# A change to a kernel

A Trainium2 kernel in raw Bass. Each change is traced through the code before it is run; then its result is given, and at the end why.

## The inputs

The reference program's inputs, by name, type and shape:

~~~text
L0_attn_a_x: float32 [4, 1024, 128]
L0_attn_a_Wq: float32 [128, 128]
L0_attn_a_Wk: float32 [128, 128]
L0_attn_a_Wv: float32 [128, 128]
L0_attn_a_Wo: float32 [128, 128]
L0_attn_b_Wq: float32 [128, 128]
L0_attn_b_bq: float32 [128]
L0_attn_b_Wk: float32 [128, 128]
L0_attn_b_bk: float32 [128]
L0_attn_b_Wv: float32 [128, 128]
L0_attn_b_bv: float32 [128]
L0_attn_b_Wa: float32 [16, 128]
L0_attn_b_ba: float32 [16]
L0_attn_b_Wb: float32 [16, 128]
L0_attn_b_bb: float32 [16]
L0_attn_b_conv_q: float32 [128, 1, 4]
L0_attn_b_conv_k: float32 [128, 1, 4]
L0_attn_b_conv_v: float32 [128, 1, 4]
L0_attn_b_Wo: float32 [128, 128]
L0_attn_b_bo: float32 [128]
L0_ffn_gate_w: float32 [128, 8]
L0_ffn_w1: float32 [8, 128, 256]
L0_ffn_w2: float32 [8, 256, 128]
L0_ffn_w3: float32 [8, 128, 256]
~~~

## The kernel

This version passes the check below. Parts that the changes do not touch are left out, as marked.

~~~python
from contextlib import ExitStack
import concourse.bass as bass
from concourse import mybir
F32 = mybir.dt.float32
BF16 = mybir.dt.bfloat16
ALU = mybir.AluOpType
ACT = mybir.ActivationFunctionType
AX = mybir.AxisListType
P = 128
H = 16
D = P // H
B = 4
S = 1024
N = B * S
NT = N // P
TB = S // P
CH = 512
# ... lines 18 to 21 left out
NPART = 3
K1 = D + 1
R_ALL = NPART * NPART * K1
R_MAX = 96
R_END = R_MAX + NPART
GH = 4
NQ = H // GH
# ... lines 29 to 31 left out
class Count:
    def __init__(self, eng, sem, start=0):
        self.eng, self.sem, self.n = eng, sem, start
    def done(self, ins):
        ins.then_inc(self.sem, 1)
        self.n = self.n + 1
        self.eng.wait_ge(self.sem, self.n)
def wait_used(eng, sem, value):
    if not (isinstance(value, int) and value <= 0):
# ... lines 41 to 78 left out
def load_and_turn_weights(nc, g, ins):
    with ExitStack() as ctx:
# ... lines 81 to 96 left out
        s_chain = m.sem("chain")
# ... lines 98 to 147 left out
        def _(dve):
            chain = Count(dve, s_chain)
# ... lines 150 to 154 left out
            chain.done(dve.tensor_reduce(headsum[:, :, :], qk, AX.X, ALU.add))
            chain.done(dve.tensor_scalar(headmean[:, :, :], headsum[:, :, :], 1.0 / D, None, ALU.mult))
            chain.done(dve.tensor_tensor(g.wT[:, 0:2, :].rearrange("p w (d h) -> p w h d", h=H), qk,
                                         headmean[:, :, :].unsqueeze(3).to_broadcast([P, 2, H, D]), ALU.subtract))
# ... lines 159 to 163 left out
def bn_stats_of(nc, g, tile):
    if isinstance(tile, int):
# ... lines 166 to 169 left out
def layer_norm_scales(nc, g, phase):
    with ExitStack() as ctx:
# ... lines 172 to 179 left out
        s_chain = m.sem("chain")
# ... lines 181 to 185 left out
        def _(dve):
            dve.memset(eps[:, :], LN_EPS).then_inc(s_eps, 1)
            chain = Count(dve, s_chain)
            stats = g.stats
            dve.tensor_tensor(msum[:, :], stats[:, :, 1], stats[:, :, 4], ALU.add)
            chain.done(dve.tensor_tensor(mdiff[:, :], stats[:, :, 1], stats[:, :, 4], ALU.subtract))
            dve.tensor_tensor(m2[:, :], stats[:, :, 2], stats[:, :, 5], ALU.add)
            chain.done(dve.scalar_tensor_tensor(out=var[:, :], in0=mdiff[:, :], scalar=0.25 * P,
# ... lines 194 to 205 left out
def project_qkv(nc, g, scr):
    with ExitStack() as ctx:
# ... lines 208 to 210 left out
        parts = [m.sb(f"parts_{w}", [P, 2, NPART, CH], BF16) for w in "qk"]
        square = [m.sb(f"square_{w}", [P, 2, CH]) for w in "qk"]
        rest = [m.sb(f"rest_{w}", [P, 2, CH]) for w in "qk"]
        vparts = m.sb("vparts", [48, 2, NPART, CH], BF16)
# ... lines 215 to 252 left out
        def _(act):
# ... lines 254 to 261 left out
            def body(i, last):
                for p in range(2):
# ... lines 264 to 266 left out
                    for w in range(2):
# ... lines 268 to 270 left out
                        act.activation(parts[w][:, p, 0, :], ps_qk[w][p][:, :], ACT.Copy).then_inc(s_p1[w][p], 1)
                    for w in range(2):
                        act.wait_ge(s_r[w][p], i + 1)
                        act.activation(parts[w][:, p, 1, :], rest[w][:, p, :], ACT.Copy).then_inc(s_p2[w][p], 1)
                    act.wait_ge(s_var[p], i + 1)
                    act.activation(vparts[:, p, 0, :], ps_var[0:48, :], ACT.Copy).then_inc(s_v1[p], 1)
                    act.wait_ge(s_vr[p], i + 1)
                    act.activation(vparts[:, p, 1, :], vrest[:, p, :], ACT.Copy).then_inc(s_v2[p], 1)
            chunk_pairs(act, body)
        @block.tensor
        def _(pe):
            def turn(i, p):
                pe.wait_ge(s_xn[p], i + 1)
                wait_used(pe, s_xnT[1 - p], i + p)
                for t in range(CT):
                    mm = pe.transpose(ps_x[:, t * P:(t + 1) * P], xn[:, p, t, :], g.ident[:, :])
                mm.then_inc(s_turn[p], 1)
            turn(0, 0)
            def body(i, last):
                for p in range(2):
                    pe.wait_ge(s_xnT[p], i + 1)
                    for w in range(2):
                        wait_used(pe, s_r[w][p], i)
                        pe.matmul(ps_qk[w][p][:, :], g.wT[:, w, :], xnT[:, p, :], start=True,
                                  stop=True).then_inc(s_proj[w][p], 1)
                    wait_used(pe, s_vout[1 - p], i + p)
                    for t in range(CT):
                        mm = pe.matmul(ps_v[:, t * P:(t + 1) * P], xnT[:, p, t * P:(t + 1) * P], g.wT[:, 2, :],
                                       start=True, stop=True)
                    mm.then_inc(s_v[p], 1)
                    if not (last and p == 1):
                        turn(i + p, 1 - p)
                    wait_used(pe, s_vr[1 - p], i + p)
                    for w in range(2):
                        pe.wait_ge(s_sq[w][p], i + 1)
                        mm = pe.matmul(ps_var[0:48, :], g.varsel[:, w, :], square[w][:, p, :],
                                       start=(w == 0), stop=(w == 1))
                    mm.then_inc(s_var[p], 1)
            chunk_pairs(pe, body)
        @block.vector
        def _(dve):
            def take_turned(i, p):
                dve.wait_ge(s_turn[p], i + 1)
                wait_used(dve, s_v[p], i)
                dve.tensor_copy(xnT[:, p, :], ps_x[:, :]).then_inc(s_xnT[p], 1)
            dve.wait_ge(s_ones, 1)
            take_turned(0, 0)
            def body(i, last):
                for p in range(2):
                    for w in range(2):
                        dve.wait_ge(s_p1[w][p], i + 1)
                        dve.tensor_tensor(rest[w][:, p, :], ps_qk[w][p][:, :], parts[w][:, p, 0, :],
                                          ALU.subtract).then_inc(s_r[w][p], 1)
                    if not (last and p == 1):
                        take_turned(i + p, 1 - p)
                    dve.wait_ge(s_v[p], i + 1)
                    for t in range(CT):
                        ins = dve.tensor_copy(g.v1[:, bass.ds((2 * i + p) * CT + t, 1), :, 0:D],
                                              ps_v[:, t * P:(t + 1) * P].rearrange("p (h d) -> p h d", h=H))
                    ins.then_inc(s_vout[p], 1)
                    for w in range(2):
                        dve.wait_ge(s_p2[w][p], i + 1)
                        dve.tensor_tensor(parts[w][:, p, 2, :], rest[w][:, p, :], parts[w][:, p, 1, :],
                                          ALU.subtract).then_inc(s_p3[w][p], 1)
                    dve.wait_ge(s_v1[p], i + 1)
                    dve.tensor_tensor(vrest[:, p, :], ps_var[0:48, :], vparts[:, p, 0, :],
                                      ALU.subtract).then_inc(s_vr[p], 1)
                    dve.wait_ge(s_v2[p], i + 1)
                    dve.tensor_tensor(vparts[:, p, 2, :], vrest[:, p, :], vparts[:, p, 1, :],
                                      ALU.subtract).then_inc(s_v3[p], 1)
            chunk_pairs(dve, body)
        @block.sync
        def _(sp):
            def body(i):
                for p in range(2):
                    at = (2 * i + p) * CH
                    for w in range(2):
                        sp.wait_ge(s_p3[w][p], i + 1)
                        sp.dma_start(scr.terms[w][:, 0:D, :, bass.ds(at, CH)].rearrange("i d h t -> (d h) i t"),
                                     parts[w][:, p, :, :]).then_inc(s_out[p], 16)
                    sp.wait_ge(s_v3[p], i + 1)
                    for w in range(2):
                        sp.dma_start(scr.terms[w][:, D, :, bass.ds(at, CH)].rearrange("i h t -> h i t"),
                                     vparts[32 * w:32 * w + H, p, :, :]).then_inc(s_out[p], 16)
            repeat(sp, NC_ // 2, body)
            for p in range(2):
                sp.wait_ge(s_out[p], 16 * NDMA * (NC_ // 2))
# ... lines 358 to 363 stand in the diff
    with ExitStack() as ctx:
        m = Mem(nc, ctx, "att")
        q_op, k_op = g.q_op, g.k_op
        probs = m.sb("probs", [P, PROBS, CH])
        vq = m.sb("vq", [P, 2, TB, 64])
        negmax = m.sb("negmax", [P, 2, STEPS])
        nm_rows = m.sb("nm_rows", [STEPS, P])
        nm_rest = m.sb("nm_rest", [STEPS, P])
        nm_parts = m.sb("nm_parts", [STEPS, 2, NPART, P], BF16)
        acc_sb = m.sb("acc_sb", [P, 2, CH])
        rsum = m.sb("rsum", [P, 2, CT, GH])
        ps_max = m.ps("ps_max", [P, 2, S])
        ps_prob = m.ps("ps_prob", [P, 2, CH])
        ps_acc = m.ps("ps_acc", [P, CH])
        ps_misc = m.ps("ps_misc", [P, CH])
        comb = ps_misc[:, P:P + CT * GH * VW].rearrange("p (t g r) -> p t g r", t=CT, g=GH)
        s_clear = m.sem("cleared")
        s_load = m.sems("loaded", NQ)
        s_scored = m.sem("scored")
        s_maxed = m.sem("maxed")
        s_nmT = m.sem("negmax_turned")
        s_nmch = m.sem("negmax_chain")
        s_nmp = m.sem("negmax_parts")
        s_nmrow = m.sem("negmax_rows")
        s_prob = m.sem("prob_scored")
        s_exp = m.sem("exped")
        s_vq = m.sem("v_staged")
        s_pv = m.sem("pv")
        s_acc = m.sem("acc_copied")
        s_comb = m.sem("combined")
        s_rsum = m.sem("rsum")
        s_misc = m.sem("misc_read")
        last_b = B - 1
        def batches(eng, body):
            body(0, True, False)
            with eng.Fori(1, last_b) as b:
                body(b, False, False)
            body(last_b, False, True)
        def prev(b, s):
            return (b, s - 1) if s else (b - 1, NQ - 1)
        def nxt(b, s, k):
            return (b, s + k) if s + k < NQ else (b + 1, s + k - NQ)
        block = m.block()
        @block.gpsimd
        def _(pool):
            pool.memset(vq[:, :, :, :], 0.0).then_inc(s_clear, 1)
            pool.wait_ge(s_clear, 1)
            def body(b, first, last):
                for s in range(NQ):
                    if not (first and s == 0):
                        pool.wait_ge(s_vq, NQ * b + s)
                    if not (first and s < 2):
                        pool.wait_ge(s_pv, 4 * TB * (NQ * b + s - 1))
                    pool.tensor_copy(vq[:, s % 2, :, 0:GH * VW],
                                     g.v1[:, bass.ds(b * TB, TB), s * GH:(s + 1) * GH, :].rearrange(
                                         "p t g r -> p t (g r)")).then_inc(s_vq, 1)
            batches(pool, body)
        @block.sync
        def _(sp):
            def load(b, s):
                heads = slice(s * GH, (s + 1) * GH)
                tok = bass.ds(b * S, S)
                for i in range(NPART):
                    row = i * NPART * K1
                    sp.dma_start(k_op[s][row:row + NPART * K1, :, :],
                                 scr.terms[1][:, :, heads, tok].rearrange("j d h t -> (j d) h t")
                                 ).then_inc(s_load[s], 16)
                    for j in range(NPART):
                        sp.dma_start(q_op[s][row + j * K1:row + (j + 1) * K1, :, :],
                                     scr.terms[0][i, :, heads, tok]).then_inc(s_load[s], 16)
            def max_rows(u, s):
                sp.wait_ge(s_nmp, u + 1)
                for i in range(NPART):
                    sp.dma_start(q_op[s][R_MAX + i:R_MAX + i + 1, :, :].rearrange("o g t -> o (g t)"),
                                 nm_parts[:, s % 2, i, :]).then_inc(s_nmrow, 16)
            for s in range(NQ):
                load(0, s)
            max_rows(0, 0)
            def body(b, first, last):
                for s in range(NQ):
                    if not (last and s == NQ - 1):
                        max_rows(NQ * b + s + 1, (s + 1) % NQ)
                    if not last:
                        sp.wait_ge(s_prob, 2 * STEPS * (NQ * b + s + 1))
                        load(b + 1, s)
            batches(sp, body)
        LOADS = 16 * (NPART + NPART * NPART)
        @block.tensor
        def _(pe):
            def scores_for_max(b, s, a, k):
                u = NQ * b + s
                if k == 0:
                    if a == 0:
                        pe.wait_ge(s_load[s], LOADS * (b + 1))
                    if not (isinstance(b, int) and b == 0 and s == 0 and a < 2):
                        pe.wait_ge(s_maxed, STEPS * u + a - 1)
                h, qt = a // TB, a % TB
                mm = pe.matmul(ps_max[:, a % 2, k * CH:(k + 1) * CH], q_op[s][0:R_ALL, h, qt * P:(qt + 1) * P],
                               k_op[s][0:R_ALL, h, k * CH:(k + 1) * CH], start=True, stop=True)
                if k == 1:
                    mm.then_inc(s_scored, 1)
            def scores_for_prob(b, s, j):
                u = NQ * b + s
                half, kt, h = j // STEPS, j % STEPS // GH, j % GH
                if j == 0:
                    pe.wait_ge(s_nmrow, 16 * NPART * (u + 1))
                if not (isinstance(b, int) and b == 0 and s == 0 and j < 2):
                    pe.wait_ge(s_exp, 2 * STEPS * u + j - 1)
                pe.matmul(ps_prob[:, j % 2, :], k_op[s][0:R_END, h, kt * P:(kt + 1) * P],
                          q_op[s][0:R_END, h, half * CH:(half + 1) * CH], start=True,
                          stop=True).then_inc(s_prob, 1)
            def pv(b, s, v, part):
                u = NQ * b + s
                half, kt = v // TB, v % TB
                cols = slice(part * CH // 2, (part + 1) * CH // 2)
                if part == 0:
                    pe.wait_ge(s_exp, 2 * STEPS * u + GH * (v + 1))
                    if v == 0:
                        pe.wait_ge(s_vq, u + 1)
                    if kt == 0 and not (isinstance(b, int) and b == 0 and s == 0 and half == 0):
                        pe.wait_ge(s_acc, 2 * u + half)
                for h in range(GH):
                    mm = pe.matmul(ps_acc[32 * h:32 * h + 32, cols], vq[:, s % 2, kt, VW * h:VW * h + 32],
                                   probs[:, (GH * v + h) % PROBS, cols], start=(kt == 0 and part == 0),
                                   stop=(kt == TB - 1 and part == 1))
                mm.then_inc(s_pv, 1)
            def combine(b, s, half, last=False):
                u = NQ * b + s
                pe.wait_ge(s_acc, 2 * u + half + 1)
                pe.wait_ge(s_misc, 3 * u + 1 + 2 * half - last)
                for t in range(CT):
                    mm = pe.matmul(comb[:, t], acc_sb[:, half, t * P:(t + 1) * P],
                                   g.ident[:, :].rearrange("p (g r) -> p g r", g=GH)[:, :, 0:VW],
                                   start=True, stop=True)
                mm.then_inc(s_comb, 1)
            def turn_max(b, s):
                u = NQ * b + s
                pe.wait_ge(s_maxed, STEPS * (u + 1))
                if not (isinstance(b, int) and b == 0 and s == 0):
                    pe.wait_ge(s_misc, 3 * u - 1)
                pe.transpose(ps_misc[0:STEPS, 0:P], negmax[:, s % 2, :], g.ident[:, :]).then_inc(s_nmT, 1)
            for a in range(STEPS):
                for k in range(2):
                    scores_for_max(0, 0, a, k)
            turn_max(0, 0)
            for a in range(LEAD):
                for k in range(2):
                    scores_for_max(0, 1, a, k)
            def body(b, first, last):
                for s in range(NQ):
                    for i in range(STEPS):
                        a = i + LEAD
                        k, a = (1, a) if a < STEPS else (2, a - STEPS)
                        for half in range(2):
                            if not (last and s + k >= NQ):
                                scores_for_max(*nxt(b, s, k), a, half)
                            scores_for_prob(b, s, 2 * i + half)
                        w = i - PV_LAG
                        for w in (w - 1, w) if w % (2 * TB) == 1 else () if w % (2 * TB) == 0 else (w,):
                            if w >= 0:
                                pv(b, s, w // 2, w % 2)
                            elif not (first and s == 0):
                                pv(*prev(b, s), (w + STEPS) // 2, w % 2)
                        if i == PV_LAG + 1 and not (first and s == 0):
# ... lines 528 to 534 stand in the diff
                pv(last_b, NQ - 1, w // 2, w % 2)
            combine(last_b, NQ - 1, 1, last=True)
        @block.scalar
        def _(act):
            def copy_acc(b, s, half, part):
                u = NQ * b + s
                if part == 0:
                    act.wait_ge(s_pv, 4 * TB * u + 2 * TB * (half + 1))
                    if not (isinstance(b, int) and b == 0 and s == 0):
                        act.wait_ge(s_comb, 2 * u + half - 1)
                cols = slice(part * CH // 2, (part + 1) * CH // 2)
                ins = act.activation(acc_sb[:, half, cols], ps_acc[:, cols], ACT.Copy)
                if part == 1:
                    ins.then_inc(s_acc, 1)
            def body(b, first, last):
                for s in range(NQ):
                    u = NQ * b + s
                    for j in range(2 * STEPS):
                        if COPY_AT <= j <= COPY_AT + 1 and not (first and s == 0):
                            copy_acc(*prev(b, s), 1, j - COPY_AT)
                        if STEPS + COPY_AT <= j <= STEPS + COPY_AT + 1:
                            copy_acc(b, s, 0, j - STEPS - COPY_AT)
                        act.wait_ge(s_prob, 2 * STEPS * u + j + 1)
                        if j % GH == 0 and not (first and s == 0 and j < PROBS):
                            act.wait_ge(s_pv, 4 * TB * u + 2 * ((j - PROBS) // GH + 1))
                        act.activation(probs[:, j % PROBS, :], ps_prob[:, j % 2, :], ACT.Exp).then_inc(s_exp, 1)
            batches(act, body)
            for part in range(2):
                copy_acc(last_b, NQ - 1, 1, part)
        @block.vector
        def _(dve):
            def reduce_max(b, s, a):
                u = NQ * b + s
                dve.wait_ge(s_scored, STEPS * u + a + 1)
                if a == 0 and not (isinstance(b, int) and b == 0 and s < 2):
# ... lines 570 to 590 stand in the diff
                dve.reciprocal(rsum[:, half, :, :], comb[:, :, :, D]).then_inc(s_rsum, 1)
                dve.wait_ge(s_rsum, 2 * u + half + 1)
                for t in range(CT):
                    tile = b * TB + half * CT + t
                    out = g.o[:, bass.ds(tile, 1), s * GH * D:(s + 1) * GH * D].rearrange(
                        "p o (g d) -> p (o g) d", g=GH)
                    ins = dve.tensor_tensor(out, comb[:, t, :, 0:D],
                                            rsum[:, half, t, :].unsqueeze(2).to_broadcast([P, GH, D]), ALU.mult)
# ... lines 599 to 605 stand in the diff
                for s in range(NQ):
                    for i in range(STEPS):
                        a = i + LEAD
                        k, a = (1, a) if a < STEPS else (2, a - STEPS)
                        if not (last and s + k >= NQ):
                            reduce_max(*nxt(b, s, k), a)
                        if i == PV_LAG + 3 and not (first and s == 0):
# ... lines 613 to 620 stand in the diff
    with ExitStack() as ctx:
        m = Mem(nc, ctx, "oproj")
        stage = m.sb("stage", [P, 2, CT, P])
        oT = m.sb("oT", [P, 2, CH])
        ps_t = [m.ps(f"ps_t{p}", [P, CH]) for p in range(2)]
        ps_y = [m.ps(f"ps_y{p}", [P, CH]) for p in range(2)]
        s_st = m.sems("staged", 2)
        s_turn = m.sems("turned", 2)
        s_oT = m.sems("oT", 2)
        s_y = m.sems("y", 2)
        s_add = m.sems("added", 2)
        block = m.block()
        @block.scalar
        def _(act):
            def body(i):
                for p in range(2):
                    wait_used(act, s_turn[p], i)
                    act.activation(stage[:, p, :, :], g.o[:, bass.ds((2 * i + p) * CT, CT), :],
                                   ACT.Copy).then_inc(s_st[p], 1)
            repeat(act, NC_ // 2, body)
        @block.tensor
        def _(pe):
            def body(i):
                for p in range(2):
                    pe.wait_ge(s_st[p], i + 1)
                    wait_used(pe, s_oT[p], i)
                    for t in range(CT):
                        mm = pe.transpose(ps_t[p][:, t * P:(t + 1) * P], stage[:, p, t, :], g.ident[:, :])
                    mm.then_inc(s_turn[p], 1)
                    pe.wait_ge(s_oT[p], i + 1)
                    wait_used(pe, s_add[p], i)
                    for t in range(CT):
                        mm = pe.matmul(ps_y[p][:, t * P:(t + 1) * P], oT[:, p, t * P:(t + 1) * P],
                                       g.wT[:, 3, :], start=True, stop=True)
                    mm.then_inc(s_y[p], 1)
            repeat(pe, NC_ // 2, body)
        @block.vector
        def _(dve):
            def body(i):
                for p in range(2):
                    dve.wait_ge(s_turn[p], i + 1)
                    wait_used(dve, s_y[p], i)
                    dve.tensor_copy(oT[:, p, :], ps_t[p][:, :]).then_inc(s_oT[p], 1)
                for p in range(2):
                    dve.wait_ge(s_y[p], i + 1)
                    xc = g.x[:, bass.ds((2 * i + p) * CT, CT), :]
                    dve.tensor_tensor(xc, xc, ps_y[p][:, :].rearrange("p (t c) -> p t c", t=CT),
                                      ALU.add).then_inc(s_add[p], 1)
                    dve.wait_ge(s_add[p], i + 1)
                    for t in range(CT):
                        bn_stats_of(nc, g, (2 * i + p) * CT + t)
            repeat(dve, NC_ // 2, body)
def moe(nc, g, ins, phase, norm_next):
    with ExitStack() as ctx:
        m = Mem(nc, ctx, phase)
        w1, w3, w2 = g.w1, g.w3, g.w2
        gate = m.sb("gate", [P, MF, CH])
        hT = m.sb("hT", [P, 2, MF, CH])
        ps_1 = [m.ps(f"ps_1{i}", [P, CH]) for i in range(MF)]
        ps_3 = [m.ps(f"ps_3{i}", [P, CH]) for i in range(MF)]
        ps_y = [m.ps(f"ps_y{i}", [P, CT, P]) for i in range(2)]
        xn = m.sb("xn", [P, CT, P])
        xnc = m.sb("xnc", [P, CH])
        xnT = m.sb("xnT", [P, N])
        logits = m.sb("logits", [P, CT, E])
        route = m.sb("route", [P, NT, E])
        rank = m.sb("rank", [P, E])
        best = m.sb("best", [P, 2, CT])
        at = m.sb("at", [P, CT, E])
        index = m.sb("index", [P, 2, CT])
        hot = [m.sb(f"hot{i}", [P, CT, E]) for i in range(2)]
        left = m.sb("left", [P, CT, E])
        gap = m.sb("gap", [P, 2, CT])
        weight = m.sb("weight", [P, 2, CT])
        ps_t = m.ps("ps_t", [P, CH])
        ps_l = m.ps("ps_l", [P, CT, E])
        s_xn = m.sem("xn")
        s_turn = m.sem("turned")
        s_xnc = m.sem("xnc")
        s_copy = m.sem("xnT")
# ... lines 701 to 725 left out
        def _(pe):
# ... lines 727 to 759 left out
            def body(c, last):
                for e in range(E):
# ... lines 762 to 764 left out
                    elif not (isinstance(c, int) and c == 0):
# ... lines 766 to 805 left out
        def _(dve):
# ... lines 807 to 812 left out
            def find_best(c, i):
                src = (logits, left)[i]
                chain = Count(dve, s_chain, ROUTE * c + 6 * i)
# ... lines 816 to 819 left out
                chain.done(dve.tensor_reduce(best[:, i, :], src[:, :, :], AX.X, ALU.max))
                chain.done(dve.tensor_tensor(at[:, :, :], src[:, :, :], wide(best[:, i, :]), ALU.is_equal))
                chain.done(dve.tensor_tensor(at[:, :, :], at[:, :, :], ranks, ALU.mult))
                chain.done(dve.tensor_reduce(index[:, i, :], at[:, :, :], AX.X, ALU.max))
                chain.done(dve.tensor_tensor(hot[i][:, :, :], wide(index[:, i, :]), ranks, ALU.is_equal))
                if i == 0:
                    chain.done(dve.scalar_tensor_tensor(out=left[:, :, :], in0=hot[0][:, :, :], scalar=-3e38,
                                                        in1=logits[:, :, :], op0=ALU.mult, op1=ALU.add))
                else:
                    dve.tensor_tensor(gap[:, 0, :], best[:, 0, :], best[:, 1, :], ALU.subtract).then_inc(s_gap, 1)
                    dve.tensor_tensor(gap[:, 1, :], best[:, 1, :], best[:, 0, :], ALU.subtract).then_inc(s_gap, 1)
            def write_route(c):
                chain = Count(dve, s_chain, ROUTE * c + 11)
                dve.wait_ge(s_weight, c + 1)
                for i in range(2):
                    chain.done(dve.tensor_tensor(hot[i][:, :, :], hot[i][:, :, :], wide(weight[:, i, :]), ALU.mult))
                chain.done(dve.tensor_tensor(route[:, bass.ds(c * CT, CT), :], hot[0][:, :, :], hot[1][:, :, :],
# ... lines 837 to 845 left out
            def add(c, e):
# ... lines 847 to 849 left out
                for t in range(CT):
                    xt = g.x[:, bass.ds(c * CT + t, 1), :].rearrange("p o c -> p (o c)")
                    ins = dve.scalar_tensor_tensor(
# ... lines 853 to 865 left out
            def body(c, last):
                for e in range(E):
# ... lines 868 to 870 left out
                    elif not (isinstance(c, int) and c == 0):
# ... lines 872 to 891 left out
def project_conv(nc, g, scr, sumsq):
    with ExitStack() as ctx:
# ... lines 894 to 1019 left out
        def _(dve):
# ... lines 1021 to 1025 left out
            def convolve(b, w):
                dve.wait_ge(s_got, UNITS * b + HB * (w + 1))
                wait_used(dve, s_z[w], b)
                taps = Count(dve, s_tap, (K - 1) * (3 * b + w))
                taps.done(dve.tensor_scalar(y[:, w, :], u[:, w, 0:S], g.conv[:, w, 0:1], None, ALU.mult))
                for j in range(1, K):
                    ins = dve.scalar_tensor_tensor(out=y[:, w, :], in0=u[:, w, j:j + S],
                                                   scalar=g.conv[:, w, j:j + 1], in1=y[:, w, :],
                                                   op0=ALU.mult, op1=ALU.add)
                    if j < K - 1:
                        taps.done(ins)
# ... lines 1037 to 1041 left out
            def body(b, last):
# ... lines 1043 to 1046 left out
                if not (isinstance(b, int) and b == 0):
# ... lines 1048 to 1067 left out
def l2_norms(nc, g, scr, sumsq, q_scale):
    with ExitStack() as ctx:
# ... lines 1070 to 1072 left out
        rows = m.sb("rows", [NT, P])
        ps = m.ps("ps", [P, P])
        s_norm = m.sem("norm")
        s_chain = m.sem("chain")
        s_turn = m.sem("turned")
        s_rows = m.sem("rows")
# ... lines 1079 to 1084 left out
        def _(dve):
            chain = Count(dve, s_chain)
            dve.wait_ge(s_norm, 1)
            chain.done(dve.tensor_scalar(norm[:, :, :], norm[:, :, :], L2_EPS, None, ALU.add))
            chain.done(dve.reciprocal(inv[:, :, :], norm[:, :, :]))
            dve.tensor_copy(q_scale[:, :], inv[:, 0, :])
            dve.wait_ge(s_turn, 1)
            dve.tensor_copy(rows[:, :], ps[0:NT, :]).then_inc(s_rows, 1)
# ... lines 1093 to 1097 left out
        def _(sp):
            sp.wait_ge(s_rows, 1)
            sp.dma_start(scr.k_scale.rearrange("(t p) -> t p", p=P), rows[:, :]).then_inc(s_out, 16)
# ... lines 1101 to 1108 left out
def solve_and_scan(nc, g, scr, q, k_chan, a_chan):
    with ExitStack() as ctx:
# ... lines 1111 to 1133 left out
        s_chain = m.sem("chain")
# ... lines 1135 to 1205 left out
        def _(dve):
            chain = Count(dve, s_chain)
# ... lines 1208 to 1217 left out
            for t in range(1, L):
                chain.done(dve.tensor_tensor(dec[:, t, :, 0:t], dec[:, t - 1, :, 0:t],
                                             a3[:, :, t:t + 1].to_broadcast([P, LB, t]), ALU.mult))
            chain.done(dve.tensor_tensor(w3, dec[:, :, :, 0].rearrange("p t c -> p c t"),
# ... lines 1222 to 1224 left out
            chain.done(dve.scalar_tensor_tensor(out=k_scale[:, :], in0=whole[:, :], scalar=-1.0,
                                                in1=ab[:, 1, :], op0=ALU.mult, op1=ALU.mult))
            chain.done(dve.tensor_tensor(X[:, D:2 * D, :], k[:, :, :], lanes(k_scale[:, :], D), ALU.mult))
            for t in range(1, L):
                prod = part[:, 0:LB * t * D].rearrange("p (c i e) -> p c i e", c=LB, e=D)
                at_t = k4[:, :, :, t].rearrange("p e c -> p c e").unsqueeze(2).to_broadcast([P, LB, t, D])
                chain.done(dve.tensor_tensor(prod, k4[:, :, :, 0:t].rearrange("p e c i -> p c i e"), at_t,
                                             ALU.mult))
                Mt = M[:, t, :, 0:t]
                chain.done(dve.tensor_reduce(Mt, prod, AX.X, ALU.add))
                chain.done(dve.tensor_tensor(Mt, Mt, dec[:, t, :, 0:t], ALU.mult))
                chain.done(dve.tensor_tensor(Mt, Mt, b3[:, :, t:t + 1].to_broadcast([P, LB, t]), ALU.mult))
            for t in range(1, L):
                prod = part[:, 0:D * LB * t].rearrange("p (r c i) -> p r c i", r=D, c=LB)
                for rows in (slice(0, D), slice(D, 2 * D)):
                    chain.done(dve.tensor_tensor(prod, X4[:, rows, :, 0:t],
                                                 M[:, t, :, 0:t].unsqueeze(1).to_broadcast([P, D, LB, t]),
                                                 ALU.mult))
                    chain.done(dve.tensor_reduce(red[:, :, :], prod, AX.X, ALU.add))
                    chain.done(dve.tensor_tensor(X4[:, rows, :, t], X4[:, rows, :, t], red[:, :, :],
                                                 ALU.subtract))
# ... lines 1246 to 1248 left out
            def body(i):
                halves = [slice(r * R // 2, (r + 1) * R // 2) for r in range(2)]
                for p in range(2):
                    dve.wait_ge(s_win[p], 16 * LOADS * (i + 1))
                    for c in range(WB):
# ... lines 1254 to 1257 left out
                        for r, rows in enumerate(halves):
                            wait_used(dve, s_step[r], STEP * n)
                            dve.tensor_tensor(p1[:, c % 2, rows, :, 0:D],
                                              St[:, rows, :].unsqueeze(2).to_broadcast([P, R // 2, L, D]),
# ... lines 1262 to 1264 left out
                        for r, rows in enumerate(halves):
                            dve.wait_ge(s_step[r], STEP * n + 1)
                            dve.tensor_reduce(xv[:, p, rows, tok], p1[:, c % 2, rows, :, :], AX.X, ALU.add
                                              ).then_inc(s_step[r], 1)
                        for r, rows in enumerate(halves):
                            dve.wait_ge(s_step[r], STEP * n + 2)
                            dve.tensor_tensor(p2[:, rows, :, 0:L],
                                              xv[:, p, rows, tok].unsqueeze(2).to_broadcast([P, R // 2, D, L]),
# ... lines 1273 to 1275 left out
                        for r, rows in enumerate(halves):
                            dve.wait_ge(s_step[r], STEP * n + 3)
                            dve.tensor_reduce(St[:, rows, :], p2[:, rows, :, :], AX.X, ALU.add
# ... lines 1279 to 1281 left out
        def _(act):
            def body(i):
                for p in range(2):
                    act.wait_ge(s_win[p], 16 * LOADS * (i + 1))
                    for c in range(WB):
# ... lines 1287 to 1290 left out
                        if isinstance(n, int) and n == 0:
# ... lines 1292 to 1305 left out
def delta_out(nc, g, scr, q_scale, q, k, a):
    with ExitStack() as ctx:
# ... lines 1308 to 1352 left out
        def _(pe):
# ... lines 1354 to 1379 left out
            def body(b):
                before = not (isinstance(b, int) and b == 0)
                for e in range(D):
# ... lines 1383 to 1385 left out
                    elif before:
# ... lines 1387 to 1394 left out
        def _(dve):
# ... lines 1396 to 1414 left out
            def add(b):
                dve.wait_ge(s_y, b + 1)
                for t in range(TB):
                    xt = g.x[:, bass.ds(b * TB + t, 1), :].rearrange("p o c -> p (o c)")
                    ins = dve.scalar_tensor_tensor(out=xt, in0=ps_y[t // CT][:, t % CT, :],
# ... lines 1420 to 1425 left out
            def body(b):
                tok = bass.ds(b * S, S)
                spread_u(b, 0)
                for e in range(D):
# ... lines 1430 to 1438 left out
                    if e == 3 and not (isinstance(b, int) and b == 0):
# ... lines 1440 to 1459 left out
def build(nc, ins, out, stop=None):
    g, scr = Shared(), Shared()
    scr.terms = [nc.dram_tensor(f"terms_{w}", (NPART, K1, H, N), BF16, kind="Internal").ap() for w in "qk"]
# ... lines 1463 to 1467 left out
    with ExitStack() as ctx:
# ... lines 1469 to 1489 left out
        with ExitStack() as actx:
            ma = Mem(nc, actx, "a")
            g.o = ma.sb("o", [P, NT, P])
            with ExitStack() as vctx:
                mv = Mem(nc, vctx, "av")
                g.v1 = mv.sb("v1", [P, NT, H, VW])
                g.q_op = [mv.sb(f"q_op{s}", [P, GH, S], BF16) for s in range(NQ)]
                g.k_op = [mv.sb(f"k_op{s}", [P, GH, S], BF16) for s in range(NQ)]
# ... lines 1498 to 1526 left out
def kernel(**inputs):
# ... lines 1528 to 1531 left out
    arrays, ins = {}, {}
    for name in _INS:
        a = np.ascontiguousarray(inputs[_LAYERS[name[0]] + name[2:]])
        arrays[f"in_{name}"] = a
        ins[name] = nc.dram_tensor(f"in_{name}", a.shape, mybir.dt.from_np(a.dtype), kind="ExternalInput").ap()
# ... lines 1537 to 1540 left out
~~~

## The check

Each version is built for the chip and then run in the instruction-level simulator with its race detector on. The run must end, and the outputs must be finite and agree with the reference within bounds. A version can fail by a data race, a semaphore race, a deadlock, NaN or inf, wrong values, a read of memory that it has not written, or a refusal by the build. The simulator fills memory that was never written with NaN and refuses most reads of bytes that still belong to an earlier tile.

## Change 1, to the kernel above

~~~diff
--- before.py
+++ after.py
@@ -358,6 +358,7 @@
 LEAD = 8
 PV_LAG = 3
 COPY_AT = 2 * PV_LAG + 1
+SPLIT = 6
 PROBS = 16
 STEPS = GH * TB
 def attend(nc, g, scr):
@@ -528,7 +529,7 @@
                             combine(*prev(b, s), 1)
                         if i == STEPS // 2 + PV_LAG + 1:
                             combine(b, s, 0)
-                        if i == STEPS - LEAD + 1 and not (last and s == NQ - 1):
+                        if i == STEPS - LEAD and not (last and s == NQ - 1):
                             turn_max(*nxt(b, s, 1))
             batches(pe, body)
             for w in range(STEPS - PV_LAG, STEPS):
@@ -570,21 +571,27 @@
                     dve.wait_ge(s_nmT, u - 1)
                 dve.tensor_reduce(negmax[:, s % 2, a:a + 1], ps_max[:, a % 2, :], AX.X, ALU.max,
                                   negate=True).then_inc(s_maxed, 1)
-            def split_max(b, s):
+            def split_max(b, s, k):
                 u = NQ * b + s
-                dve.wait_ge(s_nmT, u + 1)
-                if not (isinstance(b, int) and b == 0 and s < 2):
-                    dve.wait_ge(s_nmrow, 16 * NPART * (u - 1))
-                chain = Count(dve, s_nmch, 4 * u)
                 rows, rest, parts = nm_rows[:, :], nm_rest[:, :], nm_parts[:, s % 2]
-                ins = dve.tensor_copy(rows, ps_misc[0:STEPS, 0:P])
-                ins.then_inc(s_misc, 1)
-                dve.wait_ge(s_misc, 1 if isinstance(u, int) and u == 0 else 3 * u)
-                chain.done(dve.tensor_copy(parts[:, 0, :], rows))
-                chain.done(dve.tensor_tensor(rest, rows, parts[:, 0, :], ALU.subtract))
-                chain.done(dve.tensor_copy(parts[:, 1, :], rest))
-                chain.done(dve.tensor_tensor(rows, rest, parts[:, 1, :], ALU.subtract))
-                dve.tensor_copy(parts[:, 2, :], rows).then_inc(s_nmp, 1)
+                if k == 0:
+                    dve.wait_ge(s_nmT, u + 1)
+                    if not (isinstance(b, int) and b == 0 and s < 2):
+                        dve.wait_ge(s_nmrow, 16 * NPART * (u - 1))
+                    dve.tensor_copy(rows, ps_misc[0:STEPS, 0:P]).then_inc(s_misc, 1)
+                elif k == 1:
+                    dve.wait_ge(s_misc, 1 if isinstance(u, int) and u == 0 else 3 * u)
+                    dve.tensor_copy(parts[:, 0, :], rows).then_inc(s_nmch, 1)
+                elif k < SPLIT:
+                    dve.wait_ge(s_nmch, 4 * u + k - 1)
+                    if k == 2:
+                        dve.tensor_tensor(rest, rows, parts[:, 0, :], ALU.subtract).then_inc(s_nmch, 1)
+                    elif k == 3:
+                        dve.tensor_copy(parts[:, 1, :], rest).then_inc(s_nmch, 1)
+                    elif k == 4:
+                        dve.tensor_tensor(rows, rest, parts[:, 1, :], ALU.subtract).then_inc(s_nmch, 1)
+                    else:
+                        dve.tensor_copy(parts[:, 2, :], rows).then_inc(s_nmp, 1)
             def normalise(b, s, half):
                 u = NQ * b + s
                 dve.wait_ge(s_comb, 2 * u + half + 1)
@@ -599,7 +606,8 @@
                 ins.then_inc(s_misc, 1)
             for a in range(STEPS):
                 reduce_max(0, 0, a)
-            split_max(0, 0)
+            for k in range(SPLIT):
+                split_max(0, 0, k)
             for a in range(LEAD):
                 reduce_max(0, 1, a)
             def body(b, first, last):
@@ -613,8 +621,8 @@
                             normalise(*prev(b, s), 1)
                         if i == STEPS // 2 + PV_LAG + 3:
                             normalise(b, s, 0)
-                        if i == STEPS - LEAD + 2 and not (last and s == NQ - 1):
-                            split_max(*nxt(b, s, 1))
+                        if 0 <= i - (STEPS - LEAD + 1) < SPLIT and not (last and s == NQ - 1):
+                            split_max(*nxt(b, s, 1), i - (STEPS - LEAD + 1))
             batches(dve, body)
             normalise(last_b, NQ - 1, 1)
 def project_out_a(nc, g):
~~~

### Trace

1. Diff hunks in order.
   - The constant `SPLIT = 6` is added.
   - PE: `turn_max` moves from `i == STEPS - LEAD + 1` to `i == STEPS - LEAD`. It touches `negmax`, `ps_misc[0:32, 0:128]`, `s_maxed`, `s_misc` and `s_nmT`.
   - Vector: `split_max` takes a step `k` and issues one piece per call. It touches `nm_rows`, `nm_rest`, `nm_parts`, `ps_misc[0:32, 0:128]`, `s_nmT`, `s_misc`, `s_nmch`, `s_nmp` and `s_nmrow`. The `Count` chain is replaced by explicit waits.
   - Vector prologue: a loop over `k` in 0..5.
   - Vector body: the pieces go out at `0 <= i - (STEPS - LEAD + 1) < SPLIT`.

2. Constants: GH = 4 and TB = 8, so STEPS = 32; LEAD = 8, NQ = 4. PE turns at i = 24 instead of 25. Vector issues pieces k = 0..5 at i = 25..30, which all fit below 32, so every piece is issued once per section. The argument is `i - (STEPS - LEAD + 1)`, not the local `k` that the body sets to 1 or 2, so the reuse of that name does no harm.

3. Can the earlier `turn_max` read `negmax` before it is whole? Take u = 0, next u' = 1. It waits `pe.wait_ge(s_maxed, STEPS * (u + 1))`, that is 64. The prologue gives 32 + 8 = 40, and Vector's i = 0..23 add a = 8..31 of u' = 1, reaching 64 at i = 23. The needed scores are issued by PE at i = 23, before the turn. The Vector reduction at i = 24 belongs to u = 2 and writes the other slot, `s % 2` = 0, while the turn reads slot 1. Data complete, slot disjoint.

4. Can that earlier turn meet Vector in the `ps_misc` bank? `s_misc` gains one from the split copy and one from each `normalise`. Split(0) makes 1; normalise(0, half 0) at i = 22 makes 2; split(1) makes 3; normalise(0, half 1) at i = 6 of u = 1 makes 4; normalise(1, half 0) makes 5; split(2) makes 6. The turn for u' = 1 waits 3·1 − 1 = 2, and for u' = 2 waits 5. Both are the half-0 normalise, whose increment sits on its last multiply. The Trainium skill states that VectorE's queue is strict FIFO, so the earlier reads of `comb` are finished too. The collision rule for one bank and quadrant is met by `pe.wait_ge(s_misc, 3 * u - 1)`, wherever the call sits.

5. Does PE then write the bank while piece k = 0 reads it? The next PE writer of `ps_misc` is `combine(*prev, 1)` at i = 4 of the next section, which waits 3·0 + 1 + 2 = 3 for prev u = 0. That value comes only from the split copy. In the final section no split follows; `last=True` asks for 3·15 + 2 = 47, and split(15) makes 46 and normalise(15, half 0) makes 47. The count agrees.

6. Could i = 24 close a cycle? PE there needs `s_misc` 2 and `s_maxed` 64. Vector's i = 22 normalise needs `s_comb` 1, from `combine(b, s, 0)` at PE i = 20. Vector's i = 23 reduction needs scores from PE i = 23. Neither needs anything later on PE. `combine` at i = 20 needs `s_acc` from the ACT copies at j = 39 and 40, which need `s_pv` 16; pieces w = 0..15 are finished at PE i = 18. All suppliers precede, so PE passes.

7. Can Vector stall PE through the spread pieces? At i = 25 Vector waits `s_nmT` 2, issued by PE at i = 24. Its reductions at i = 26..30 need PE scores of the same i. PE at those i waits for `s_maxed` one reduction back, `s_exp` and `s_pv` progress, and never for `s_nmp` within the section. `s_nmp` is needed by SP for `max_rows(u + 1)`, and PE needs the resulting `s_nmrow` only at j = 0 of the next section. Vector reaches i = 30 without that section's probability scores, so the later finish costs only time.

8. Piece waits, u' = 1. k = 0: `s_nmT` 2, copy into rows, `s_misc` becomes 3. k = 1: waits 3·1 = 3; no normalise falls between i = 25 and 26, so the value is from this copy. It raises `s_nmch` from 4 to 5. k = 2 waits 4 + 1 = 5 and makes 6; k = 3 waits 6 and makes 7; k = 4 waits 7 and makes 8; k = 5 waits 8 and raises `s_nmp` to 2. For u = 0: `s_misc` 1, then `s_nmch` waits 1, 2, 3, 4. For u' = 15, waits are 61..64. Each section adds four, matching 4·u. Every read after write in the chain is therefore covered, as the Trainium skill requires even on one VectorE queue. Only Vector increments these semaphores, in its own order.

9. The removed block held the `s_nmrow` wait; is `nm_parts` still protected? It stands in k = 0, ahead of the first write of `parts` in k = 1 on the same queue. For u' = 2 it asks 48·1, which is `max_rows(0)` complete; that is the former user of slot 0. `max_rows(1)` reads slot 1. For loop values of b, the guard keeps the wait, and b = 1, s = 0 gives 48·3 for u = 4. Slot reuse holds.

10. Is `nm_rows` overwritten by the next k = 0 while the previous k = 5 still reads it? Between them the next `turn_max` waits for reductions issued after that k = 5, and k = 0 waits for its `s_nmT`. With FIFO completion the old read is over. `nm_rest` is rewritten at k = 2, later still. k = 4 overwrites rows after `s_nmch` has passed k = 2's reader. The intervening reductions touch only `negmax` and `ps_max`.

11. Last section and legality. At b = 3, s = 2 the pieces for s = 3 go out although the u + 2 reductions are skipped; at s = 3 both turn and pieces are skipped together. Every operand is unchanged: ops still start at partition 0, dtypes are as before, and no new memory is taken.

12. Forecast: no fault follows from the printed lines. The riskiest new access is the earlier transpose into `ps_misc`, closed by `pe.wait_ge(s_misc, 3 * u - 1)` together with the `s_maxed` wait; the spread chain is closed by `dve.wait_ge(s_nmch, 4 * u + k - 1)`. The version is expected to pass.

Verdict before the run: it passes the check (chance of passing: 93 in 100).

### Result

The version passed the check.

## Why change 1 passed

A near version deadlocked:

~~~text
DeadlockException: Deadlock detected!
simulate(): machine quiescent with 55 timeline(s) still parked — deadlock:
  core 0 I-1037: parked on SemWait { wait: SyncWait { sync_type: semaphore, id: 179, ant_name: Some("att_pv"), wait_mode: sem_ge_imm, wait_value: Some(32), wait_reg: None }, receive_overhead_ns: 35 }
  core 0 I-1171: parked on SemWait { wait: SyncWait { sync_type: semaphore, id: 174, ant_name: Some("att_negmax_parts"), wait_mode: sem_ge_imm, wait_value: Some(2), wait_reg: None }, receive_overhead_ns: 0 }
[cut]
~~~

From that version to this one (the hunks that bear on the fault; 3 others are left out):

~~~diff
--- before.py
+++ after.py
@@ -356,7 +356,8 @@
             for p in range(2):
                 sp.wait_ge(s_out[p], 16 * NDMA * (NC_ // 2))
-LEAD = 12
+LEAD = 8
 PV_LAG = 3
 COPY_AT = 2 * PV_LAG + 1
+SPLIT = 6
 PROBS = 16
 STEPS = GH * TB
@@ -529,5 +530,5 @@
                         if i == STEPS // 2 + PV_LAG + 1:
                             combine(b, s, 0)
-                        if i == STEPS - LEAD + 1 and not (last and s == NQ - 1):
+                        if i == STEPS - LEAD and not (last and s == NQ - 1):
                             turn_max(*nxt(b, s, 1))
             batches(pe, body)
~~~

The delicate place is the moved `turn_max`. In section u = 0 it waits `pe.wait_ge(s_misc, 3 * u - 1)`, value 2 for section 1. Only `normalise(b, s, 0)` supplies that, and Vector issues it at i = 22, behind that iteration's `reduce_max`, which needs PE's i = 22 scores. So the turn must stand at PE i = 22 or later. With `LEAD = 8` and `if i == STEPS - LEAD`, it stands at 24. The required `combine` stands earlier, at i = 20.

The near version had `LEAD = 12` with `STEPS - LEAD + 1`, putting the turn at i = 21. There PE awaits `s_misc` 2 and never issues i = 22 scores, so Vector stops before its normalise: a cycle.

The message fits but cuts those two waits. `att_negmax_parts` 2 is SP in `max_rows(1, 1)`, since only `split_max(0, 0)` has finished. `att_pv` 32 is likely Pool staging s = 2; PE has made 19 by the end of i = 21's `pv`.

The rule comes from the code: a wait in one queue must not need another queue's work that in turn needs later entries of the first. Spreading the split stays correct through `dve.wait_ge(s_nmch, 4 * u + k - 1)`.

On a chip. No chip run of this version is shown, and a pass in the simulator leaves that open.

The trace in hindsight. The forecast was right; step 6 decided it, by placing the suppliers of the turn's wait before PE i = 24.

Step 5, "split(15) makes 46": it makes 45 (3·15); `normalise(14, 1)` makes 46 and `normalise(15, 0)` 47, so the wait of 47 still closes.

Step 7, "waits for `s_maxed` one reduction back": the value counts a − 1 reductions, so it awaits reduction a − 2, two back.

Step 7, "`s_exp` and `s_pv` progress": PE has no wait on `s_pv`, which its own `pv` increments and which ACT and Pool wait on; at those i its `pv` waits `s_exp`.

The pass settles the doubts about the earlier turn and the spread chain in the simulator only.

To carry over. When a lead constant or a turn's position moves in software-pipelined queues, work out the iteration of each wait and of its supplier, including what stands ahead of the supplier in its own queue. Here, for its `s_misc` wait, the turn had to be at i = 22 or later.
